# A change to a kernel

A Trainium2 kernel in raw Bass for eight cores. Each change is traced through the code before it is run; then its result is given, and at the end why.

## The kernel

This version passes the check below.

~~~python
import concourse.bass as bass
from concourse import mybir
from contextlib import ExitStack
CORES = 8
P = 128
def chunk_cuts(tables, emb_width):
    per = P // emb_width
    return [0, *range(per - 1, tables, per), tables]
def build(B, TABLES, VOCAB, EMB, NUMS, H1, H2, H3, CROSS):
    fp32, fp32r, i32 = mybir.dt.float32, mybir.dt.float32r, mybir.dt.int32
    ALU = mybir.AluOpType
    ACT = mybir.ActivationFunctionType
    AX = mybir.AxisListType
    TILES = B // P
    assert TILES == 2 and B == TILES * P
    M1, M3 = H1 // P, H3 // P
    BANK = 512
    HALVES = H1 // BANK
    assert HALVES == 2
    M_PER_HALF = M1 // HALVES
    cuts = chunk_cuts(TABLES, EMB)
    CHUNKS = len(cuts) - 1
    VECS = 2 * CROSS + 1
    DOTS = CROSS + 1
    W_COL = CROSS
    NUM_AT = cuts[1] * EMB
    ONE_AT = NUM_AT + NUMS
    assert ONE_AT < P
    B3_AT = CHUNKS * VECS
    WCH_AT = B3_AT + M3
    BC_AT = WCH_AT + M3
    SMALL = BC_AT + 1
    BETA01, BETA02, BETA12, GAMMA0, GAMMA1, GAMMA2, B3WC = range(7)
    TOTAL, ONE_BETA01, ONE_BETA12 = range(7, 10)
    BIAS_DOTS = ((CROSS + 1, 1), (CROSS + 1, 2), (CROSS + 2, 2),
                 (CROSS + 1, W_COL), (CROSS + 2, W_COL), (CROSS + 3, W_COL))
    W1_CUTS = (0, 1, 4, CHUNKS)
    W2_LOADS = 2
    W2_PIECES = 4
    M_PER_LOAD, M_PER_PIECE = M1 // W2_LOADS, M1 // W2_PIECES
    HEAD_AFTER = 3
    PARTS = ((0, H2 // 2), (H2 // 2, H2))
    def tables(k):
        return range(cuts[k], cuts[k + 1])
    def width(k):
        return ONE_AT + 1 if k == 0 else len(tables(k)) * EMB
    def column(t):
        k = max(k for k in range(CHUNKS) if cuts[k] <= t)
        return k * P + (t - cuts[k]) * EMB
    XW = (CHUNKS - 1) * P + width(CHUNKS - 1)
    DOTS_CUT = (CHUNKS - 2) * P
    nc = bass.Bass("TRN2", target_bir_lowering=False)
    def given(name, shape, dt=fp32):
        return nc.dram_tensor(name, shape, dt, kind="ExternalInput").ap()
    cat = given("cat", [P, TILES, TABLES], i32)
    num = given("num", [P, TILES, NUMS])
    emb = given("emb", [TABLES, VOCAB, EMB])
    small = given("small", [P, SMALL])
    w1 = given("w1", [P, CHUNKS, H1])
    w2 = given("w2", [P, M1, H2])
    b2 = given("b2", [1, H2])
    dot_vecs = given("dot_vecs", [P, DOTS, XW])
    w3T = given("w3T", [P, M3, H2])
    out = nc.dram_tensor("out", [1, B], fp32, kind="ExternalOutput").ap()
    rows = emb.rearrange("t v e -> (t v) e")
    ctx = ExitStack()
    def sb(name, shape, dt=fp32):
        return ctx.enter_context(nc.sbuf_tensor(name, shape, dt))
    def pb(name):
        return ctx.enter_context(nc.psum_tensor(name, [P, BANK], fp32))
    def sem(name):
        return ctx.enter_context(nc.semaphore(name))
    with ctx:
        cat_sb = sb("cat_sb", [P, TILES, TABLES], i32)
        table_no = sb("table_no", [P, TILES, TABLES])
        clipped = sb("clipped", [P, TILES, TABLES])
        lifted = sb("lifted", [P, TILES, TABLES])
        idx = sb("idx", [P, TILES, TABLES], i32)
        x = sb("x", [P, TILES, CHUNKS * P])
        xT = sb("xT", [P, CHUNKS, B])
        h = sb("h", [P, TILES, H1])
        h_hi = sb("h_hi", [P, TILES, H1], fp32r)
        h_lo = sb("h_lo", [P, TILES, H1], fp32r)
        small_sb = sb("small_sb", [P, SMALL])
        w1_sb = sb("w1_sb", [P, CHUNKS, H1])
        w2_sb = sb("w2_sb", [P, M1, H2])
        w2_hi = sb("w2_hi", [P, M1, H2], fp32r)
        w2_lo = sb("w2_lo", [P, M1, H2], fp32r)
        b2_sb = sb("b2_sb", [1, H2])
        dot_vecs_sb = sb("dot_vecs_sb", [P, DOTS, XW])
        prod = sb("prod", [P, DOTS, XW])
        w3T_sb = sb("w3T_sb", [P, M3, H2])
        vecs = small_sb[:, 0:B3_AT].rearrange("p (k v) -> p k v", v=VECS)
        ident = sb("ident", [P, P])
        ones = sb("ones", [P, P])
        warm = sb("warm", [P, 1])
        wch_rep = sb("wch_rep", [P, M3, P])
        head_bc = sb("head_bc", [P, H2])
        bias_prod = sb("bias_prod", [P, 7, CHUNKS])
        bias_part = sb("bias_part", [P, 7])
        cst = sb("cst", [P, 10])
        relu2 = sb("relu2", [P, TILES, H2])
        dots_sb = sb("dots_sb", [P, TILES, DOTS])
        rest_dots = sb("rest_dots", [P, DOTS])
        p1, p2, p3, cross, crossed = (sb(n, [P, TILES]) for n in ("p1", "p2", "p3", "cross", "crossed"))
        deep = sb("deep", [P, TILES + 1])
        prob = sb("prob", [1, B])
        acc1 = [[pb(f"acc1_{j}_{b}") for b in range(HALVES)] for j in range(TILES)]
        turned = pb("turned")
        hT = [pb(f"hT_{b}") for b in range(HALVES)]
        acc2_0 = pb("acc2_0")
        acc2_a, acc2_b = acc1[0]
        sums = acc2_0[:, 0:7]
        head_ps = acc2_0
        row = turned[0:1, 0:B]
        cat_in = sem("cat_in")
        small_in = sem("small_in")
        num_in = sem("num_in")
        b2_in = sem("b2_in")
        dot_vecs_in = sem("dot_vecs_in")
        w1_in = [sem(f"w1_in{i}") for i in range(len(W1_CUTS) - 1)]
        w2_in = [sem(f"w2_in{i}") for i in range(W2_LOADS)]
        w3_in = sem("w3_in")
        tables_numbered = sem("tables_numbered")
        pads_set = sem("pads_set")
        ident_zero = sem("ident_zero")
        ident_set = sem("ident_set")
        ones_set = sem("ones_set")
        idx_step = sem("idx_step")
        idx_ready = sem("idx_ready")
        landed = [[sem(f"landed{j}_{k}") for k in range(CHUNKS)] for j in range(TILES)]
        wch_spread = sem("wch_spread")
        bias_step = sem("bias_step")
        bias_part_ready = sem("bias_part_ready")
        sums_done = sem("sums_done")
        cst_step = sem("cst_step")
        head_done = sem("head_done")
        head_ready = sem("head_ready")
        transposed = sem("transposed")
        xT_ready = sem("xT_ready")
        l1_done = sem("l1_done")
        h_ready = [[sem(f"h_ready{j}_{b}") for b in range(HALVES)] for j in range(TILES)]
        hT_done = sem("hT_done")
        hi_ready = sem("hi_ready")
        lo_ready = sem("lo_ready")
        w2_hi_ready = sem("w2_hi_ready")
        w2_lo_ready = sem("w2_lo_ready")
        l2_done = sem("l2_done")
        deep_ready = sem("deep_ready")
        dots_ready = [sem(f"dots_ready{j}") for j in range(TILES)]
        dots_summed = sem("dots_summed")
        cross_step = sem("cross_step")
        crossed_ready = sem("crossed_ready")
        row_done = sem("row_done")
        prob_ready = sem("prob_ready")
        stored = sem("stored")
        block = ctx.enter_context(nc.Block())
        def half(b):
            return slice(b * BANK, (b + 1) * BANK)
        @block.sync
        def _(sp):
            sp.dma_start(cat_sb[:, :, :], cat).then_inc(cat_in, 16)
            for i, (lo, hi) in enumerate(zip(W1_CUTS[:-1], W1_CUTS[1:])):
                sp.dma_start(w1_sb[:, lo:hi, :], w1[:, lo:hi, :]).then_inc(w1_in[i], 16)
                if i == 1:
                    sp.dma_start(w3T_sb[:, :, :], w3T).then_inc(w3_in, 16)
            for i in range(W2_LOADS):
                part = slice(i * M_PER_LOAD, (i + 1) * M_PER_LOAD)
                sp.dma_start(w2_sb[:, part, :], w2[:, part, :]).then_inc(w2_in[i], 16)
            sp.dma_start(dot_vecs_sb[:, :, :], dot_vecs).then_inc(dot_vecs_in, 16)
            sp.wait_ge(prob_ready, 1)
            sp.dma_start(out, prob[:, :]).then_inc(stored, 16)
            sp.wait_ge(stored, 16)
        @block.gpsimd
        def _(pool):
            pool.iota(table_no[:, :, :], pattern=[[0, TILES], [1, TABLES]], base=0, channel_multiplier=0,
                      allow_small_or_imprecise_dtypes=True).then_inc(tables_numbered, 1)
            pool.memset(ident[:, :], 0.0).then_inc(ident_zero, 1)
            pool.memset(x[:, :, ONE_AT:ONE_AT + 1], 1.0).then_inc(pads_set, 1)
            pool.memset(x[:, :, ONE_AT + 1:P], 0.0).then_inc(pads_set, 1)
            pool.wait_ge(ident_zero, 1)
            pool.affine_select(out=ident[:, :], in_=ident[:, :], compare_op=ALU.not_equal, fill=1.0,
                               base=0, pattern=[[-1, P]], channel_multiplier=1).then_inc(ident_set, 1)
            for j in range(TILES):
                for k in range(CHUNKS):
                    if j == 0 and k < 2:
                        pool.wait_ge(idx_ready, k + 1)
                    for t in tables(k):
                        pool.indirect_dma_start(
                            out=x[:, j, column(t):column(t) + EMB], out_offset=None, in_=rows,
                            in_offset=bass.IndirectOffsetOnAxis(ap=idx[:, j, t:t + 1], axis=0),
                        ).then_inc(landed[j][k], 16)
        @block.scalar
        def _(act):
            act.dma_start(small_sb[:, :], small).then_inc(small_in, 16)
            act.dma_start(x[:, :, NUM_AT:ONE_AT], num).then_inc(num_in, 16)
            act.dma_start(b2_sb[:, :], b2).then_inc(b2_in, 16)
            act.wait_ge(ones_set, 1)
            act.activation(warm[:, :], ones[:, 0:1], ACT.Sigmoid)
            act.wait_ge(small_in, 16)
            for c in range(M3):
                act.activation(wch_rep[:, c, :], ones[:, :], ACT.Copy,
                               scale=small_sb[:, WCH_AT + c:WCH_AT + c + 1]).then_inc(wch_spread, 1)
            for i in range(W2_PIECES):
                if i % (W2_PIECES // W2_LOADS) == 0:
                    act.wait_ge(w2_in[i // (W2_PIECES // W2_LOADS)], 16)
                part = slice(i * M_PER_PIECE, (i + 1) * M_PER_PIECE)
                act.activation(w2_hi[:, part, :], w2_sb[:, part, :], ACT.Copy).then_inc(w2_hi_ready, 1)
            act.wait_ge(head_done, 1)
            act.activation(head_bc[:, :], head_ps[:, :], ACT.Copy).then_inc(head_ready, 1)
            def relu1(j, b):
                act.wait_ge(l1_done, j * HALVES + b + 1)
                act.activation(h[:, j, half(b)], acc1[j][b][:, :], ACT.Relu).then_inc(h_ready[j][b], 1)
            def high(j, b):
                act.wait_ge(hT_done, j * HALVES + b + 1)
                act.activation(h_hi[:, j, half(b)], hT[b][:, :], ACT.Copy).then_inc(hi_ready, 1)
            for b in range(HALVES):
                relu1(0, b)
            for b in range(HALVES):
                high(0, b)
            relu1(1, 0)
            for b in range(HALVES):
                high(1, b)
            act.wait_ge(row_done, 1)
            act.activation(prob[:, :], row, ACT.Sigmoid).then_inc(prob_ready, 1)
        @block.tensor
        def _(pe):
            pe.wait_ge(ones_set, 1)
            pe.wait_ge(bias_part_ready, 1)
            pe.matmul(sums, ones[:, :], bias_part[:, :], start=True, stop=True).then_inc(sums_done, 1)
            def turn(j, k):
                if j == 0 and k == 0:
                    pe.wait_ge(num_in, 16)
                    pe.wait_ge(pads_set, 2)
                pe.wait_ge(landed[j][k], 16 * len(tables(k)))
                n = width(k)
                pe.transpose(turned[0:n, 0:P], x[:, j, k * P:k * P + n], ident[:, :]).then_inc(transposed, 1)
            def layer1(j, k):
                if j == 0 and k in W1_CUTS:
                    pe.wait_ge(w1_in[W1_CUTS.index(k)], 16)
                pe.wait_ge(xT_ready, j * CHUNKS + k + 1)
                n = width(k)
                for b in range(HALVES):
                    mm = pe.matmul(acc1[j][b][:, :], xT[0:n, k, j * P:(j + 1) * P], w1_sb[0:n, k, half(b)],
                                   start=(k == 0), stop=(k == CHUNKS - 1))
                    if k == CHUNKS - 1:
                        mm.then_inc(l1_done, 1)
            def turn_h(j, b):
                pe.wait_ge(h_ready[j][b], 1)
                for i in range(M_PER_HALF):
                    m = b * M_PER_HALF + i
                    mm = pe.transpose(hT[b][:, i * P:(i + 1) * P], h[:, j, m * P:(m + 1) * P], ident[:, :])
                mm.then_inc(hT_done, 1)
            def bias2(acc, lo, hi):
                pe.matmul(acc[:, 0:hi - lo], ones[0:1, :], b2_sb[:, lo:hi], start=True, stop=False,
                          skip_group_check=True)
            def layer2(j, ms, acc, lo, hi, last):
                for m in ms:
                    if j == 0:
                        pe.wait_ge(w2_lo_ready, m // M_PER_PIECE + 1)
                    pe.wait_ge(hi_ready, j * HALVES + m // M_PER_HALF + 1)
                    for w in (w2_hi, w2_lo):
                        pe.matmul(acc[:, 0:hi - lo], h_hi[:, j, m * P:(m + 1) * P], w[:, m, lo:hi], start=False,
                                  stop=False, skip_group_check=True)
                for m in ms:
                    pe.wait_ge(lo_ready, j * HALVES + m // M_PER_HALF + 1)
                    mm = pe.matmul(acc[:, 0:hi - lo], h_lo[:, j, m * P:(m + 1) * P], w2_hi[:, m, lo:hi], start=False,
                                   stop=(last and m == ms[-1]), skip_group_check=True)
                if last:
                    mm.then_inc(l2_done, 1)
            def to_row(column, j, start, stop):
                return pe.matmul(row[:, j * P:(j + 1) * P], column, ident[:, :], start=start, stop=stop,
                                 skip_group_check=True)
            pe.wait_ge(ident_set, 1)
            for k in range(CHUNKS):
                turn(0, k)
                layer1(0, k)
                if k == HEAD_AFTER:
                    pe.wait_ge(cst_step, 1)
                    pe.wait_ge(wch_spread, M3)
                    pe.wait_ge(w3_in, 16)
                    for c in range(M3):
                        mm = pe.matmul(head_ps[:, :], wch_rep[:, c, :], w3T_sb[:, c, :], start=(c == 0),
                                       stop=(c == M3 - 1))
                    mm.then_inc(head_done, 1)
            for k in range(CHUNKS):
                turn(1, k)
                if k < HALVES:
                    turn_h(0, k)
                elif k < HALVES + W2_PIECES:
                    if k == HALVES:
                        pe.wait_ge(b2_in, 16)
                        pe.wait_ge(head_ready, 1)
                        bias2(acc2_0, 0, H2)
                    i = k - HALVES
                    layer2(0, [*range(i * M_PER_PIECE, (i + 1) * M_PER_PIECE)], acc2_0, 0, H2, i == W2_PIECES - 1)
                layer1(1, k)
            for acc, part in zip((acc2_a, acc2_b), PARTS):
                bias2(acc, *part)
            for b in range(HALVES):
                turn_h(1, b)
            pe.wait_ge(crossed_ready, 1)
            to_row(crossed[:, 0:1], 0, True, False)
            pe.wait_ge(deep_ready, 1)
            to_row(deep[:, 0:1], 0, False, True)
            both = [*zip((acc2_a, acc2_b), PARTS)]
            for acc, part in both:
                layer2(1, [*range(M_PER_HALF)], acc, *part, False)
            for acc, part in both:
                layer2(1, [*range(M_PER_HALF, M1)], acc, *part, True)
            pe.wait_ge(crossed_ready, TILES)
            to_row(crossed[:, 1:2], 1, False, False)
            for part in range(len(PARTS)):
                pe.wait_ge(deep_ready, TILES + part)
                mm = to_row(deep[:, 1 + part:2 + part], 1, False, part == len(PARTS) - 1)
            mm.then_inc(row_done, 1)
        @block.vector
        def _(dve):
            nc.vector.memset(ones[:, :], 1.0).then_inc(ones_set, 1)
            dve.wait_ge(cat_in, 16)
            dve.wait_ge(tables_numbered, 1)
            flat = [t[:, :, :].rearrange("p t c -> p (t c)") for t in (cat_sb, clipped, lifted, table_no, idx)]
            for i, part in enumerate((slice(0, cuts[1]), slice(cuts[1], TILES * TABLES))):
                given_no, clip, lift, number, at = (t[:, part] for t in flat)
                nc.vector.tensor_scalar(clip, given_no, float(VOCAB - 1), float(-VOCAB),
                                        ALU.min, ALU.max).then_inc(idx_step, 1)
                nc.vector.scalar_tensor_tensor(lift, given_no, 0.0, number, ALU.is_lt, ALU.add).then_inc(idx_step, 1)
                dve.wait_ge(idx_step, 2 * (i + 1))
                nc.vector.scalar_tensor_tensor(at, lift, float(VOCAB), clip, ALU.mult, ALU.add).then_inc(idx_ready, 1)
            nc.vector.memset(bias_prod[:, :, :], 0.0).then_inc(bias_step, 1)
            dve.wait_ge(small_in, 16)
            dve.wait_ge(bias_step, 1)
            for i, (u, v) in enumerate(BIAS_DOTS):
                nc.vector.tensor_tensor(bias_prod[:, i, :], vecs[:, :, u], vecs[:, :, v], ALU.mult).then_inc(bias_step, 1)
            nc.vector.tensor_tensor(bias_prod[:, B3WC, 0:M3], small_sb[:, B3_AT:B3_AT + M3],
                                    small_sb[:, WCH_AT:WCH_AT + M3], ALU.mult).then_inc(bias_step, 1)
            dve.wait_ge(bias_step, 1 + len(BIAS_DOTS) + 1)
            nc.vector.tensor_reduce(bias_part[:, :], bias_prod[:, :, :], AX.X, ALU.add).then_inc(bias_part_ready, 1)
            dve.wait_ge(sums_done, 1)
            nc.vector.tensor_copy(cst[:, 0:7], sums).then_inc(cst_step, 1)
            dve.wait_ge(cst_step, 1)
            nc.vector.scalar_tensor_tensor(cst[:, TOTAL:TOTAL + 1], cst[:, GAMMA2:GAMMA2 + 1], cst[:, B3WC:B3WC + 1],
                                           small_sb[:, BC_AT:BC_AT + 1], ALU.add, ALU.add).then_inc(cst_step, 1)
            for plus_one, of in ((ONE_BETA01, BETA01), (ONE_BETA12, BETA12)):
                nc.vector.tensor_scalar(cst[:, plus_one:plus_one + 1], cst[:, of:of + 1], 1.0, None,
                                        ALU.add).then_inc(cst_step, 1)
            def const(i):
                return cst[:, i:i + 1]
            def copy_turned(j, k):
                dve.wait_ge(transposed, j * CHUNKS + k + 1)
                n = width(k)
                nc.vector.tensor_copy(xT[0:n, k, j * P:(j + 1) * P], turned[0:n, 0:P]).then_inc(xT_ready, 1)
            def dots(j, first, last, into):
                for k in range(first // P, -(-last // P)):
                    dve.wait_ge(landed[j][k], 16 * len(tables(k)))
                if j == 0:
                    dve.wait_ge(num_in, 16)
                    dve.wait_ge(pads_set, 2)
                    dve.wait_ge(dot_vecs_in, 16)
                for d in range(DOTS):
                    nc.vector.scalar_tensor_tensor(prod[:, d, first:last], x[:, j, first:last], 1.0,
                                                   dot_vecs_sb[:, d, first:last], ALU.mult, ALU.mult,
                                                   accum_out=into[:, d:d + 1]).then_inc(dots_ready[j], 1)
            def low(j, b):
                dve.wait_ge(hi_ready, j * HALVES + b + 1)
                nc.vector.tensor_tensor(h_lo[:, j, half(b)], hT[b][:, :], h_hi[:, j, half(b)].bitcast(fp32),
                                        ALU.subtract).then_inc(lo_ready, 1)
            def low2(i):
                dve.wait_ge(w2_hi_ready, i + 1)
                part = slice(i * M_PER_PIECE, (i + 1) * M_PER_PIECE)
                nc.vector.tensor_tensor(w2_lo[:, part, :], w2_sb[:, part, :], w2_hi[:, part, :].bitcast(fp32),
                                        ALU.subtract).then_inc(w2_lo_ready, 1)
            def deep_share(j, share, acc, lo, hi, done):
                dve.wait_ge(l2_done, done)
                nc.vector.scalar_tensor_tensor(relu2[:, j, lo:hi], acc[:, 0:hi - lo], 0.0,
                                               head_bc[:, lo:hi], ALU.max, ALU.mult,
                                               accum_out=share).then_inc(deep_ready, 1)
            def cross_layers(j):
                STEPS = 6
                dot = [dots_sb[:, j, d:d + 1] for d in range(DOTS)]
                q1, q2, q3, q = (a[:, j:j + 1] for a in (p1, p2, p3, cross))
                nc.vector.tensor_scalar(q1, dot[0], 1.0, None, ALU.add).then_inc(cross_step, 1)
                dve.wait_ge(cross_step, j * STEPS + 1)
                nc.vector.tensor_scalar(q2, dot[1], q1, const(ONE_BETA01), ALU.mult, ALU.add).then_inc(cross_step, 1)
                nc.vector.tensor_scalar(q3, dot[2], q1, const(BETA02), ALU.mult, ALU.add).then_inc(cross_step, 1)
                nc.vector.tensor_scalar(q, dot[3], q1, const(GAMMA0), ALU.mult, ALU.add).then_inc(cross_step, 1)
                dve.wait_ge(cross_step, j * STEPS + 4)
                nc.vector.tensor_scalar(q3, q3, q2, const(ONE_BETA12), ALU.mult, ALU.add).then_inc(cross_step, 1)
                nc.vector.tensor_scalar(q, q, q2, const(GAMMA1), ALU.mult, ALU.add).then_inc(cross_step, 1)
                dve.wait_ge(cross_step, j * STEPS + 6)
                nc.vector.tensor_scalar(crossed[:, j:j + 1], q, q3, const(TOTAL), ALU.mult, ALU.add).then_inc(crossed_ready, 1)
            for k in range(CHUNKS):
                copy_turned(0, k)
            low2(0)
            low2(1)
            for k in range(CHUNKS):
                if k == CHUNKS - 1:
                    dve.wait_ge(head_ready, 1)
                    deep_share(0, deep[:, 0:1], acc2_0, 0, H2, 1)
                copy_turned(1, k)
                if k == 0:
                    dots(0, 0, XW, dots_sb[:, 0, :])
                elif k < 3:
                    low(0, k - 1)
                    low2(k + 1)
                elif k == 3:
                    dve.wait_ge(dots_ready[0], DOTS)
                    dve.wait_ge(cst_step, 4)
                    cross_layers(0)
                elif k == 4:
                    dots(1, 0, DOTS_CUT, dots_sb[:, 1, :])
            dve.wait_ge(l1_done, TILES * HALVES)
            nc.vector.tensor_scalar(h[:, 1, half(1)], acc1[1][1][:, :], 0.0, None, ALU.max).then_inc(h_ready[1][1], 1)
            for b in range(HALVES):
                low(1, b)
            dots(1, DOTS_CUT, XW, rest_dots)
            dve.wait_ge(dots_ready[1], 2 * DOTS)
            nc.vector.tensor_tensor(dots_sb[:, 1, :], dots_sb[:, 1, :], rest_dots[:, :], ALU.add).then_inc(dots_summed, 1)
            dve.wait_ge(dots_summed, 1)
            cross_layers(1)
            deep_share(1, deep[:, 1:2], acc2_a, *PARTS[0], 2)
            deep_share(1, deep[:, 2:3], acc2_b, *PARTS[1], 3)
    return nc
def kernel(r_categorical_input, L0_rec_numerical_input, L0_rec_emb_tables, L0_rec_alphas, L0_rec_cross_bias,
           L0_rec_W1, L0_rec_b1, L0_rec_W2, L0_rec_b2, L0_rec_W3, L0_rec_b3, L0_rec_Wc, L0_rec_bc):
    import numpy as np
    from concourse.bass_utils import run_bass_kernel_spmd
    cat, num, emb = (np.asarray(a) for a in (r_categorical_input, L0_rec_numerical_input, L0_rec_emb_tables))
    alphas, cross_bias = np.asarray(L0_rec_alphas), np.asarray(L0_rec_cross_bias)
    W1, b1, W2, b2 = (np.asarray(a) for a in (L0_rec_W1, L0_rec_b1, L0_rec_W2, L0_rec_b2))
    W3, b3, Wc, bc = (np.asarray(a) for a in (L0_rec_W3, L0_rec_b3, L0_rec_Wc, L0_rec_bc))
    rows = cat.shape[0] // CORES
    tiles = rows // P
    tables, vocab, emb_width = emb.shape
    D, H1 = W1.shape
    H2, H3 = W3.shape
    cuts = chunk_cuts(tables, emb_width)
    embs, nums = tables * emb_width, num.shape[1]
    chunk_rows = [[*range(lo * emb_width, hi * emb_width)] for lo, hi in zip(cuts[:-1], cuts[1:])]
    chunk_rows[0] += range(embs, D)
    def by_chunk(a):
        padded = np.zeros((P, len(cuts) - 1, a.shape[1]), np.float32)
        for k, at in enumerate(chunk_rows):
            padded[:len(at), k] = a[at]
        return padded
    w1 = by_chunk(W1)
    w1[len(chunk_rows[0]), 0] = b1
    vecs = by_chunk(np.concatenate([alphas, Wc[:D].T, cross_bias], axis=0).T)
    used = (len(cuts) - 2) * P + len(chunk_rows[-1])
    dot_vecs = vecs[:, :, :alphas.shape[0] + 1].transpose(2, 1, 0).reshape(alphas.shape[0] + 1, -1)[:, :used]
    small = np.concatenate([vecs.reshape(P, -1), b3.reshape(-1, P).T, Wc[D:].reshape(-1, P).T,
                            np.repeat(bc.reshape(1, 1), P, axis=0)], axis=1)
    shared = {
        "emb": np.ascontiguousarray(emb), "small": np.ascontiguousarray(small), "w1": w1,
        "w2": np.ascontiguousarray(W2.reshape(-1, P, H2).transpose(1, 0, 2)), "b2": np.ascontiguousarray(b2.reshape(1, H2)),
        "dot_vecs": np.ascontiguousarray(np.repeat(dot_vecs[None], P, axis=0)),
        "w3T": np.ascontiguousarray(W3.T.reshape(-1, P, H2).transpose(1, 0, 2)),
    }
    in_maps = []
    for c in range(CORES):
        mine = slice(c * rows, (c + 1) * rows)
        in_maps.append({**shared,
                        "cat": np.ascontiguousarray(cat[mine].reshape(tiles, P, tables).transpose(1, 0, 2)),
                        "num": np.ascontiguousarray(num[mine].reshape(tiles, P, nums).transpose(1, 0, 2))})
    nc = build(rows, tables, vocab, emb_width, num.shape[1], H1, H2, H3, alphas.shape[0])
    res = run_bass_kernel_spmd(nc, in_maps, core_ids=list(range(CORES)))
    return np.concatenate([res.results[c]["out"].reshape(rows, 1) for c in range(CORES)], axis=0)
~~~

## The check

Each version is built for the chip and then run in the instruction-level simulator with its race detector on. The run must end, and the outputs must be finite and agree with the reference within bounds. A version can fail by a data race, a semaphore race, a deadlock, NaN or inf, wrong values, a read of memory that it has not written, or a refusal by the build. The simulator fills memory that was never written with NaN and refuses most reads of bytes that still belong to an earlier tile.

## Change 1, to the kernel above

~~~diff
--- before.py
+++ after.py
@@ -34,6 +34,7 @@
     TOTAL, ONE_BETA01, ONE_BETA12 = range(7, 10)
     BIAS_DOTS = ((CROSS + 1, 1), (CROSS + 1, 2), (CROSS + 2, 2),
                  (CROSS + 1, W_COL), (CROSS + 2, W_COL), (CROSS + 3, W_COL))
+    IN_FLIGHT = 3
     W1_CUTS = (0, 1, 4, CHUNKS)
     W2_LOADS = 2
     W2_PIECES = 4
@@ -186,6 +187,10 @@
                     if j == 0 and k < 2:
                         pool.wait_ge(idx_ready, k + 1)
                     for t in tables(k):
+                        if (j, t) >= (0, IN_FLIGHT):
+                            done_j, done_t = divmod(j * TABLES + t - IN_FLIGHT, TABLES)
+                            done_k = max(c for c in range(CHUNKS) if cuts[c] <= done_t)
+                            pool.wait_ge(landed[done_j][done_k], 16 * (done_t - cuts[done_k] + 1))
                         pool.indirect_dma_start(
                             out=x[:, j, column(t):column(t) + EMB], out_offset=None, in_=rows,
                             in_offset=bass.IndirectOffsetOnAxis(ap=idx[:, j, t:t + 1], axis=0),
~~~

### Trace

1. Hunk one adds the Python constant `IN_FLIGHT = 3`, which allocates nothing. Hunk two adds, inside the gather loop on the Pool queue, a `pool.wait_ge(landed[done_j][done_k], 16 * (done_t - cuts[done_k] + 1))` ahead of each `indirect_dma_start` from the fourth gather on. It touches only the `landed` semaphores. No buffer, bank or shape changes.

2. Names and tuples. `(j, t) >= (0, IN_FLIGHT)` is false for (0,0), (0,1), (0,2), and true for (0,3) and for every (1, t), because the first element decides. `TABLES`, `CHUNKS` and `cuts` are in scope. The variable `k` of the enclosing loop is not rebound, since the comprehension uses `c`. The build has nothing new to refuse here: a wait on a semaphore is a form that Pool already uses with `idx_ready`.

3. Sizes. TABLES and EMB come from inputs not printed. `cuts` is `[0, per-1, 2*per-1, ..., TABLES]`, and the PE loop needs CHUNKS of at least 6 for all four W2 pieces (`elif k < HALVES + W2_PIECES`). Since `cuts[1]` carries per - 1 tables, two usable examples are per = 4 (cuts 0, 3, 7, 11, ...) and per = 2 (cuts 0, 1, 3, 5, ...).

4. Can a wait ask for a gather not yet issued? At (0,3), divmod(0, TABLES) gives (0, 0). At (1,0), divmod(TABLES - 3, TABLES) gives (0, TABLES - 3). At the last trip, (1, TABLES - 1), it gives (1, TABLES - 4). The target is always three gathers behind, hence already issued. The asked value is 16 times that table's position in its chunk, counted from one, and never exceeds the full `16 * len(tables(k))`. The count is reachable, so no hang arises here.

5. Do the new waits hold up `idx_ready`? For per = 4, `pool.wait_ge(idx_ready, 2)` comes before t = 3, and the new wait follows it. The DVE produces both `idx_ready` increments from `cat_in` and `tables_numbered`, with no dependence on a gather. No cycle through DVE or PE closes: PE waits on `landed`, and Pool waits on nothing that PE raises.

6. Who may raise the counted semaphore? Each gather ends in `.then_inc(landed[j][k], 16)`, one semaphore for all tables of a chunk. With per = 4, gathers t = 0, 1, 2 are issued without any wait between them, all on `landed[0][0]`. Before t = 3 comes `wait_ge(landed[0][0], 16)`. Does value 16 identify gather 0? The total that may arrive is 48, from three gathers in flight. The Trainium skill's DMA page says that two DMAs in flight sharing one semaphore can let such a wait pass before the earlier has landed, because the later one's engine completions fill the count. Gather 1, gather 2 or a mixture can supply the 16.

7. Does Pool queue order rescue it? The same page states that descriptors on one engine start in order but nothing orders the sixteen engines, and that only a completion semaphore orders DMAs. No wait stands between gathers 0, 1 and 2. So the intermediate threshold is met by different increments, and this suspicion stays open.

8. Middle trips, per = 4: at t = 6 the wait is on `landed[0][0] >= 48`, the full total, which is unambiguous. At t = 7 the wait is on `landed[0][1] >= 16` while t = 3, 4, 5, 6 have been issued on that semaphore. Only earlier chunk 0 gathers are proved landed, so gathers 4 to 6 can also raise it. With per = 2, t = 3 waits for the complete single-table chunk 0, but t = 4 waits for `landed[0][1] >= 16` with t = 1 and t = 2 both outstanding. The ambiguity appears for either size.

9. Does data suffer? Each gather writes its own columns of `x`; PE `turn` and DVE `dots` still wait for the complete `16 * len(tables(k))`. Nothing reads `x` on the strength of the partial wait. Values would be right, and no memory race follows.

10. Weighing: hang, bounds and data order close by steps 4, 5 and 9. The fault is the partial wait on a semaphore that several unordered gathers raise, present from the first or second new wait on every schedule. The check has a race detector for semaphores, and the original only waited for full totals on `landed`. The forecast is a semaphore race at a new Pool wait.

Verdict before the run: it fails with a semaphore race (chance of passing: 10 in 100).

### Result

The version failed with a semaphore race.

~~~text
SemaphoreRace: Pool (I-75) waits for semaphore $118 landed0_0 >= 16, which can be met by Pool (I-69) (incremented it to 16) and also by Pool (I-73) (incremented it to 48): on hardware the wait may pass after either.
~~~

## Trying a fix

Step 6 found it: I-75 is the new wait for `landed0_0` (semaphore $118) at 16, while I-69 and I-73 are gathers 0 and 2, the latter raising it to 48. Each semaphore needs one gather in flight, so three rotating semaphores replace the chunk totals, which also mends later partial waits.

~~~diff
--- before.py
+++ after.py
@@ -130,5 +130,5 @@
         idx_step = sem("idx_step")
         idx_ready = sem("idx_ready")
-        landed = [[sem(f"landed{j}_{k}") for k in range(CHUNKS)] for j in range(TILES)]
+        landed = [sem(f"landed{s}") for s in range(IN_FLIGHT)]
         wch_spread = sem("wch_spread")
         bias_step = sem("bias_step")
@@ -157,4 +157,6 @@
         stored = sem("stored")
         block = ctx.enter_context(nc.Block())
+        def wait_landed(engine, g):
+            engine.wait_ge(landed[g % IN_FLIGHT], 16 * (g // IN_FLIGHT + 1))
         def half(b):
             return slice(b * BANK, (b + 1) * BANK)
@@ -188,12 +190,11 @@
                         pool.wait_ge(idx_ready, k + 1)
                     for t in tables(k):
-                        if (j, t) >= (0, IN_FLIGHT):
-                            done_j, done_t = divmod(j * TABLES + t - IN_FLIGHT, TABLES)
-                            done_k = max(c for c in range(CHUNKS) if cuts[c] <= done_t)
-                            pool.wait_ge(landed[done_j][done_k], 16 * (done_t - cuts[done_k] + 1))
+                        g = j * TABLES + t
+                        if g >= IN_FLIGHT:
+                            wait_landed(pool, g - IN_FLIGHT)
                         pool.indirect_dma_start(
                             out=x[:, j, column(t):column(t) + EMB], out_offset=None, in_=rows,
                             in_offset=bass.IndirectOffsetOnAxis(ap=idx[:, j, t:t + 1], axis=0),
-                        ).then_inc(landed[j][k], 16)
+                        ).then_inc(landed[g % IN_FLIGHT], 16)
         @block.scalar
         def _(act):
@@ -238,5 +239,6 @@
                     pe.wait_ge(num_in, 16)
                     pe.wait_ge(pads_set, 2)
-                pe.wait_ge(landed[j][k], 16 * len(tables(k)))
+                for t in tables(k):
+                    wait_landed(pe, j * TABLES + t)
                 n = width(k)
                 pe.transpose(turned[0:n, 0:P], x[:, j, k * P:k * P + n], ident[:, :]).then_inc(transposed, 1)
@@ -358,5 +360,6 @@
             def dots(j, first, last, into):
                 for k in range(first // P, -(-last // P)):
-                    dve.wait_ge(landed[j][k], 16 * len(tables(k)))
+                    for t in tables(k):
+                        wait_landed(dve, j * TABLES + t)
                 if j == 0:
                     dve.wait_ge(num_in, 16)
~~~

Gather g is issued only after gather g - 3 has completed on the same semaphore, so its increments come in one fixed order and every threshold names one gather. On PE and DVE, an increment beyond the awaited count is ordered after the counted ones, hence safe. Fewer semaphores are used, though their counts grow past one chunk's total. A wrong index or a rejected running count is the remaining risk, and it looks small. Chance of passing: 93 in 100.

The patched version passed the check.

The run confirms the cause; the patched version was not run on a chip. The patch cures the fault: the limit of three gathers stays, and the PE and DVE waits gain no order that the Pool waits do not already give. It gives up only the chunk totals. "Each semaphore needs one gather in flight" is too broad: the passing kernel had several, because its waits asked for full totals.

## Why change 1 failed

The deciding rule is in the message, and the Trainium skill's DMA page agrees: completions of several DMAs sharing one semaphore can fill a threshold early. The passing kernel shared semaphores too, but PE and DVE waited only for the full `16 * len(tables(k))`.

In the failing version the early wait would only loosen the throttle on a chip: by the code each gather writes its own columns of `x`, whose readers wait for full totals.

The trace in hindsight. The forecast was right, by the real cause, and step 6 decided it. The message also narrows the size left open in step 3: chunk 0 holds at least three tables, which rules out per = 2 but does not by itself fix per at 4.

Step 8 miscounts twice for per = 4. "at t = 6 the wait is on `landed[0][0] >= 48`" should be `landed[0][1] >= 16`, as done_t = 3 starts chunk 1; the 48 belongs to t = 5. The wait at t = 6 is therefore ambiguous too, since gathers 3, 4 and 5 have all been issued on that semaphore. "At t = 7 the wait is on `landed[0][1] >= 16`" should be 32, as done_t = 4. Its per = 2 case recounts correctly. The patched version passed, so no second fault showed.

To carry over. When a change adds a wait on a semaphore that several DMAs increment, check that every increment which the wait does not count is ordered after the wait, or after the increments that it counts. If one is ordered after neither, the wait does not identify which DMA landed.
